# A change to a kernel

A Trainium2 kernel in raw Bass. Each change is traced through the code before it is run; then its result is given, and at the end why.

## The inputs

From the reference program:

~~~python
kernel_name = 'mk_seq_postln_d2_jaxref_r8_9fff14'
~~~

The reference program's inputs, by name, type and shape:

~~~text
L0_attn_q: float32 [2, 1024, 128]
L0_attn_Wq: float32 [128, 128]
L0_attn_Wk: float32 [128, 128]
L0_attn_Wv: float32 [128, 128]
L0_attn_Wo: float32 [128, 128]
L0_attn_gamma: float32 [16]
L0_ffn_gate_w: float32 [64, 128]
L0_ffn_gate_bias: float32 [64]
L0_ffn_Wg: float32 [64, 88, 128]
L0_ffn_Wu: float32 [64, 88, 128]
L0_ffn_Wd: float32 [64, 128, 88]
L0_ffn_Sg: float32 [176, 128]
L0_ffn_Su: float32 [176, 128]
L0_ffn_Sd: float32 [128, 176]
L1_attn_W_q: float32 [128, 128]
L1_attn_W_k: float32 [128, 128]
L1_attn_W_v: float32 [128, 128]
L1_attn_W_o: float32 [128, 128]
L1_attn_W_down_kv: float32 [128, 32]
L1_attn_W_up_k: float32 [32, 128]
L1_attn_W_up_v: float32 [32, 128]
L1_ffn_Wfc_s: float32 [128, 512]
L1_ffn_bfc_s: float32 [512]
L1_ffn_Wproj_s: float32 [512, 128]
L1_ffn_bproj_s: float32 [128]
L1_ffn_Wr: float32 [128, 8]
L1_ffn_Wfc: float32 [8, 128, 512]
L1_ffn_bfc: float32 [8, 512]
L1_ffn_Wproj: float32 [8, 512, 128]
L1_ffn_bproj: float32 [8, 128]
~~~

## The kernel

This version passes the check below. Parts that the changes do not touch are left out, as marked.

~~~python
from contextlib import ExitStack
import numpy as np
import concourse.bass as bass
from concourse import mybir
F32 = mybir.dt.float32
F32R = mybir.dt.float32r
BF16 = mybir.dt.bfloat16
ALU = mybir.AluOpType
ACT = mybir.ActivationFunctionType
AX = mybir.AxisListType
B, S, E = 2, 1024, 128
TOK = B * S
# ... lines 13 to 20 left out
NG = TOK // GW
# ... lines 22 to 30 left out
SHI = 2 * I0
CHS = -(-SHI // P)
# ... lines 33 to 192 left out
def attention_l0(nc, X, shared, OC, kept, load_ahead):
    NT = len(TILES0)
    RING, LAG, VALUES = 3, 2, B
# ... lines 196 to 198 left out
    with ExitStack() as ctx:
# ... lines 200 to 210 left out
        with nc.Block() as block:
# ... lines 212 to 246 left out
            def _(pe):
# ... lines 248 to 263 left out
                def weigh(it, T, half):
                    b, q = it // NQUAD, it % NQUAD
                    if half == 0:
                        pe.wait_ge(masked, it * STEPS + (T + 1) * HQ)
                        if T == 0 and it:
                            pe.wait_ge(out_read, it)
                    done = 0
                    for kb, c0, w in TILES0[T]:
                        for a, e in pieces(0, w):
                            at, done = done, done + e - a
                            if at // GW != half:
                                continue
                            for j in range(HQ):
                                v0 = (q * HQ + j) * HD
                                last = nc.tensor.matmul(OUT[j * HP:j * HP + HD, a:e], V[:, b * KB + kb, v0:v0 + HD],
                                                        PR[T][:, j, c0 + a:c0 + e], start=(T == 0), stop=(T == NT - 1),
                                                        skip_group_check=True)
                    if half == (WIDTH0[T] - 1) // GW:
                        last.then_inc(pv_done, 1)
# ... lines 283 to 286 left out
                for T in range(LAG):
# ... lines 288 to 290 left out
                for it in range(NIT):
                    for T in range(NT):
                        for j in range(HQ):
                            if T + LAG < NT:
                                scores(it, T + LAG, j)
                            elif it + 1 < NIT:
                                scores(it + 1, T + LAG - NT, j)
                            half = {1: 0, 3: 1}.get(j) if T else {2: 0, 3: 1}.get(j)
                            if half is not None and half <= (WIDTH0[T] - 1) // GW:
                                weigh(it, T, half)
# ... lines 301 to 340 left out
def normalise(nc, name, X, consts, signals, turn, Y=None, update=None, C=None, out=None, load_ahead=None, ahead=None):
    TG = GW // P
    with ExitStack() as ctx:
# ... lines 344 to 360 left out
        with nc.Block() as block:
# ... lines 362 to 371 left out
            def _(pe):
# ... lines 373 to 399 left out
                for g in range(1, NG):
                    variance_of(g)
                    spread_inverse(g - 1)
                    if ahead is not None and g >= 2:
                        ahead.logits_of(pe, g - 2, done, base + g - 1, C[g - 2])
                spread_inverse(NG - 1)
                if ahead is not None:
                    for g in range(NG - 2, NG):
                        ahead.logits_of(pe, g, done, base + g + 1, C[g])
            @block.scalar
            def _(act):
# ... lines 411 to 416 left out
                for g in range(NG):
                    act.wait_ge(variance, base + g + 1)
                    nc.scalar.activation(dev_of[:, g], scale[g][:, 0:TG], ACT.Sqrt, bias=consts["eps"][:]).then_inc(dev, 1)
                    if ahead is not None and g >= 2:
                        ahead.high_of_x(act, g - 2, done, base + g - 1)
                if ahead is not None:
                    for g in range(NG - 2, NG):
                        ahead.high_of_x(act, g, done, base + g + 1)
                    for g in range(NG):
                        ahead.scores_of(act, g, C[g])
            if ahead is not None:
                @block.gpsimd
                def _(pool):
                    for c in range(ahead.FIRST):
                        ahead.split(pool, c)
                    for g in range(NG):
                        ahead.low_of_x(pool, g)
# ... lines 434 to 478 left out
        sp.dma_start(self.spread[:], spread).then_inc(self.loaded, 16)
    def first_term(self, g):
        rows = slice(0, (NQUAD - 1) * HQ * HD)
        return self.centred_weights[rows, 0], self.OC[rows, g * GW:(g + 1) * GW]
    def last_term(self, g):
        if g < NG // 2:
            return super().last_term(g)
        return self.centred_weights[:, 1], self.last[:, g - NG // 2]
NT_TOK = TOK // P
NSLOT, NRAW = 8, 4
TG0 = NT_TOK // NG
class AheadMoeL0:
    FIRST = 3
    def __init__(self, nc, ctx, X, a):
        sb, sem = sbuf(nc, ctx), Sems(nc, ctx)
        self.nc, self.X, self.a = nc, X, a
        self.W, self.bias = sb("r0_W", [P, NE0], F32), sb("r0_bias", [P, NE0], F32)
        self.tri = sb("r0_tri", [P, NGRP + 1, NGRP], F32)
        self.scores = sb("r0_scores", [P, NT_TOK, NE0], F32)
        self.XH, self.XL = sb("e0_XH", [P, TOK], F32R), sb("e0_XL", [P, TOK], F32R)
        self.RAW = [sb(f"e0_RAW{s}", [P, 3, P], F32) for s in range(NRAW)]
        self.WH = [sb(f"e0_WH{s}", [P, 3, P], F32R) for s in range(NSLOT)]
        self.WL = [sb(f"e0_WL{s}", [P, 3, P], F32R) for s in range(NSLOT)]
        self.w_loaded = [sem(f"w_loaded{s}") for s in range(NRAW)]
        self.loaded, self.x_high, self.x_split, self.w_high, self.w_low_pool, self.w_low_dve, self.logits, self.scored, self.down_done = (
            sem(f"r0_{n}") for n in ("loaded", "x_high", "x_split", "w_high", "w_low_pool", "w_low_dve", "logits", "scored", "down_done"))
    def load(self, sp):
        sp.dma_start(self.W[:], self.a["gate_w"]).then_inc(self.loaded, 16)
        self.load_chunk(sp, 0)
        sp.dma_start(self.bias[:], self.a["gate_bias"].partition_broadcast(P)).then_inc(self.loaded, 16)
        sp.dma_start(self.tri[:], self.a["earlier"].partition_broadcast(P)).then_inc(self.loaded, 16)
        for c in range(1, NRAW):
            self.load_chunk(sp, c)
    def load_chunk(self, sp, c):
        if c >= NRAW:
            self.await_low(sp, c - NRAW)
        if NRAW <= c < NRAW + CHS:
            sp.wait_ge(self.down_done, (c - NRAW + 1) * NG)
        sp.dma_start(self.RAW[c % NRAW][:], self.a["w_chunks"][c]).then_inc(self.w_loaded[c % NRAW], 16)
    def split(self, pool, c):
        raw, high, low = self.RAW[c % NRAW], self.WH[c % NSLOT], self.WL[c % NSLOT]
        pool.wait_ge(self.w_loaded[c % NRAW], (c // NRAW + 1) * 16)
        if c >= NSLOT:
            pool.wait_ge(self.down_done, (c - NSLOT + 1) * NG)
        self.nc.gpsimd.tensor_copy(high[:], raw[:]).then_inc(self.w_high, 1)
        if c < NSLOT:
            pool.wait_ge(self.w_high, c + 1)
            self.nc.gpsimd.tensor_tensor(low[:], raw[:], high[:].bitcast(F32), ALU.subtract).then_inc(self.w_low_pool, 1)
    def split_low(self, dve, c):
        raw, high, low = self.RAW[c % NRAW], self.WH[c % NSLOT], self.WL[c % NSLOT]
        dve.wait_ge(self.w_high, c + 1)
        self.nc.vector.tensor_tensor(low[:], raw[:], high[:].bitcast(F32), ALU.subtract).then_inc(self.w_low_dve, 1)
    def await_low(self, eng, c):
        if c < NSLOT:
            eng.wait_ge(self.w_low_pool, c + 1)
        else:
            eng.wait_ge(self.w_low_dve, c - NSLOT + 1)
    def logits_of(self, pe, g, normed, count, bank):
        if g == 0:
            pe.wait_ge(self.loaded, 48)
        pe.wait_ge(normed, count)
        for t in range(TG0):
            tile = g * TG0 + t
            last = self.nc.tensor.matmul(bank[:, t * NE0:(t + 1) * NE0], self.X[:, tile * P:(tile + 1) * P], self.W[:],
                                         start=True, stop=True)
        last.then_inc(self.logits, 1)
    def scores_of(self, act, g, bank):
        act.wait_ge(self.logits, g + 1)
        self.nc.scalar.activation(self.scores[:, g * TG0:(g + 1) * TG0].rearrange("p t e -> p (t e)"), bank[:, 0:TG0 * NE0],
                                  ACT.Sigmoid).then_inc(self.scored, 1)
    def high_of_x(self, act, g, normed, count):
        at = slice(g * GW, (g + 1) * GW)
        act.wait_ge(normed, count)
        self.nc.scalar.activation(self.XH[:, at], self.X[:, at], ACT.Copy).then_inc(self.x_high, 1)
    def low_of_x(self, pool, g):
        at = slice(g * GW, (g + 1) * GW)
        pool.wait_ge(self.x_high, g + 1)
        self.nc.gpsimd.tensor_tensor(self.XL[:, at], self.X[:, at], self.XH[:, at].bitcast(F32), ALU.subtract).then_inc(self.x_split, 1)
def moe_l0(nc, X, Y, last_outputs, ahead, consts, routing, part):
    NR = 3
# ... lines 559 to 570 stand in the diff
            yield e, max(e * I0, r0) - r0, min((e + 1) * I0, r0 + P) - r0
    def route_count(c):
        return 16 * sum(len(list(segments(d))) for d in range(CHS, c + 1) if d % NR == c % NR)
    def on_pool(n):
        return n % 2 == 1
    def low_on_pool(n):
        return sum(on_pool(m) for m in range(NSH, n + 1))
    XH, XL, RAW, WH, WL, sc = ahead.XH, ahead.XL, ahead.RAW, ahead.WH, ahead.WL, ahead.scores
    with ExitStack() as ctx:
        sb, pb, sem = sbuf(nc, ctx), psum(nc, ctx), Sems(nc, ctx)
        ROUTE = [sb(f"e0_ROUTE{s}", [P, TOK], F32) for s in range(NR)]
        SG = [sb(f"e0_SG{s}", [P, GW], F32) for s in range(2)]
        T = [sb(f"e0_T{s}", [P, GW], F32) for s in range(NTR)]
        HH = [sb(f"e0_HH{s}", [P, GW], F32R) for s in range(NH)]
        HL = [sb(f"e0_HL{s}", [P, GW], F32R) for s in range(NH)]
        rw = sb("r0_rw", [P, NT_TOK, NE0], F32)
        RT = sb("r0_RT", [NE0, TOK], F32)
        top = sb("r0_top", [P, NT_TOK, 8], F32)
        den = sb("r0_den", [P, NT_TOK], F32)
        best, low_best, second, ranks, below = (sb(f"r0_{n}", [P, NT_TOK, NGRP], F32) for n in ("best", "low", "second", "ranks", "below"))
        ch, t1 = (Y[:, n * NT_TOK * NE0:(n + 1) * NT_TOK * NE0].rearrange("p (t e) -> p t e", e=NE0) for n in range(2))
        t2 = last_outputs[:].rearrange("p h c -> p (h c)").rearrange("p (t e) -> p t e", e=NE0)
        acc = [pb(f"e0_acc{g}") for g in range(NG)]
        psG = [pb(f"e0_psG{s}") for s in range(2)]
        psU = [pb(f"e0_psU{s}") for s in range(2)]
        banks = (psG[0], psU[0], psG[1], psU[1])
        down_done = ahead.down_done
        route_loaded = [sem(f"route_loaded{s}") for s in range(NR)]
        gate_ready, up_ready, silu_done, mul_done, h_ready, high_done, low_dve, low_pool, y_done = (
            sem(n) for n in ("gate_ready", "up_ready", "silu_done", "mul_done", "h_ready", "high_done", "low_dve", "low_pool", "y_done"))
        step, weights_ready, turned, kept, stored = (sem(f"r0_{n}") for n in ("step", "weights_ready", "turned", "kept", "stored"))
        def grp(g):
            return slice(g * GW, (g + 1) * GW)
        with nc.Block() as block:
            @block.sync
            def _(sp):
                def load_route(c):
                    if c >= CHS + NR:
                        sp.wait_ge(h_ready, (c - NR - CHS + 1) * NG)
# ... lines 610 to 616 stand in the diff
                    sp.dma_start(routing[:, grp(g)], RT[:, grp(g)]).then_inc(stored, 16)
# ... lines 618 to 642 stand in the diff
                    nc.tensor.matmul(ps[:], WH[s][:, i, :], XH[:, grp(g)], start=True, stop=False)
                    nc.tensor.matmul(ps[:], WH[s][:, i, :], XL[:, grp(g)], start=False, stop=False)
                    return nc.tensor.matmul(ps[:], WL[s][:, i, :], XH[:, grp(g)], start=False, stop=True)
                def turn_weights():
                    pe.wait_ge(weights_ready, 1)
                    pe.wait_ge(silu_done, TURN)
                    pe.wait_ge(mul_done, TURN)
                    for g in range(NG):
                        for t in range(TG0):
                            last = nc.tensor.transpose(banks[g][0:NE0, t * P:(t + 1) * P], rw[:, g * TG0 + t], consts["ident"][:])
                        last.then_inc(turned, 1)
                def down_shared(n):
                    pe.wait_ge(mul_done, n + 1)
                    nc.tensor.matmul(acc[n % NG][:], RAW[n // NG][:, 2, :], T[n % NTR][:], start=(n < NG), stop=True,
                                     skip_group_check=True).then_inc(down_done, 1)
                def down(n):
                    s, g = n // NG % NSLOT, n % NG
                    if on_pool(n):
                        pe.wait_ge(low_pool, low_on_pool(n))
                    else:
                        pe.wait_ge(low_dve, n - NSH + 1 - low_on_pool(n))
                    for w, h in ((WH, HH), (WL, HH), (WH, HL)):
                        last = nc.tensor.matmul(acc[g][:], w[s][:, 2, :], h[n % NH][:], start=False, stop=True, skip_group_check=True)
                    last.then_inc(down_done, 1)
                for n in range(N):
                    s, g = n // NG % NSLOT, n % NG
                    if n == TURN:
                        turn_weights()
                    if n < NG:
                        pe.wait_ge(ahead.x_split, g + 1)
                    if g == 0:
                        ahead.await_low(pe, n // NG)
                    if n >= 2:
                        pe.wait_ge(silu_done, n - 1)
                    if TURN <= n < TURN + 2:
                        pe.wait_ge(kept, 2 * (n - TURN + 1))
                    product(psG[n % 2], s, 0, g).then_inc(gate_ready, 1)
                    if n >= 2:
                        pe.wait_ge(mul_done, n - 1)
# ... lines 682 to 690 stand in the diff
                def silu(n):
                    act.wait_ge(gate_ready, n + 1)
                    if n >= 2:
                        act.wait_ge(mul_done, n - 1)
                    nc.scalar.activation(SG[n % 2][:], psG[n % 2][:], ACT.Silu).then_inc(silu_done, 1)
                def high(n):
                    act.wait_ge(h_ready, n - NSH + 1)
# ... lines 698 to 712 stand in the diff
                links, products = [0], [0]
                def product(n):
                    dve.wait_ge(up_ready, n + 1)
                    dve.wait_ge(silu_done, n + 1)
                    if NTR <= n < NTR + NSH:
                        dve.wait_ge(down_done, n - NTR + 1)
                    elif n >= NTR and on_pool(n - NTR):
                        dve.wait_ge(low_pool, low_on_pool(n - NTR))
                    nc.vector.tensor_tensor(T[n % NTR][:], SG[n % 2][:], psU[n % 2][:], ALU.mult).then_inc(mul_done, 1)
                def weigh(n):
                    c, g = n // NG, n % NG
                    dve.wait_ge(mul_done, n + 1)
                    if g == 0:
                        dve.wait_ge(route_loaded[c % NR], route_count(c))
                    nc.vector.tensor_tensor(T[n % NTR][:], T[n % NTR][:], ROUTE[c % NR][:, grp(g)], ALU.mult).then_inc(h_ready, 1)
                def low(n):
                    if on_pool(n):
                        return
                    dve.wait_ge(high_done, n - NSH + 1)
                    nc.vector.tensor_tensor(HL[n % NH][:], T[n % NTR][:], HH[n % NH][:].bitcast(F32), ALU.subtract)\
                        .then_inc(low_dve, 1)
                def link(ins, then=0):
                    links[0] += 1
                    ins.then_inc(step, 1)
                    for _ in range(then):
                        product(products[0])
                        products[0] += 1
                    dve.wait_ge(step, links[0])
                by_group = ch.rearrange("p t (g e) -> p (t g) e", g=NGRP)
                flat = lambda t: t[:].rearrange("p t g -> p (t g)")
                wide = lambda t, k: flat(t).unsqueeze(2).to_broadcast([P, NT_TOK * NGRP, k])
                upper = t1.rearrange("p t e -> p (t e)")[:, 0:NT_TOK * NE0 // 2].rearrange("p (g e) -> p g e", e=GSZ // 2)
                lower = t1.rearrange("p t e -> p (t e)")[:, NT_TOK * NE0 // 2:].rearrange("p (g e) -> p g e", e=GSZ // 2)
                quarter = lambda n: t2.rearrange("p t e -> p (t e)")[:, n * NT_TOK * NE0 // 4:(n + 1) * NT_TOK * NE0 // 4]\
                    .rearrange("p (g e) -> p g e", e=GSZ // 4)
                first, other, third = quarter(0), quarter(1), quarter(2)
                dve.wait_ge(ahead.loaded, 48)
                dve.wait_ge(ahead.scored, NG)
                link(v.tensor_tensor(ch, sc[:], ahead.bias[:].unsqueeze(1).to_broadcast([P, NT_TOK, NE0]), ALU.add))
                v.tensor_tensor(upper, by_group[:, :, 0:4], by_group[:, :, 4:8], ALU.max)
                link(v.tensor_tensor(lower, by_group[:, :, 0:4], by_group[:, :, 4:8], ALU.min), 1)
                v.tensor_tensor(first, upper[:, :, 0:2], upper[:, :, 2:4], ALU.max)
                v.tensor_tensor(other, upper[:, :, 0:2], upper[:, :, 2:4], ALU.min)
                link(v.tensor_tensor(third, lower[:, :, 0:2], lower[:, :, 2:4], ALU.max), 1)
                link(v.tensor_tensor(other, other, third, ALU.max))
                v.tensor_tensor(flat(best).unsqueeze(2), first[:, :, 0:1], first[:, :, 1:2], ALU.max)
                v.tensor_tensor(flat(low_best).unsqueeze(2), first[:, :, 0:1], first[:, :, 1:2], ALU.min)
                link(v.tensor_tensor(flat(second).unsqueeze(2), other[:, :, 0:1], other[:, :, 1:2], ALU.max), 1)
                link(v.tensor_tensor(second[:], second[:], low_best[:], ALU.max))
                link(v.tensor_tensor(best[:], best[:], second[:], ALU.add), 1)
                others = best[:].unsqueeze(2).to_broadcast([P, NT_TOK, NGRP, NGRP])
                own = best[:].unsqueeze(3).to_broadcast([P, NT_TOK, NGRP, NGRP])
                pair = t1.rearrange("p t (i j) -> p t i j", i=NGRP)
                link(v.tensor_tensor(pair, others, own, ALU.is_ge), 1)
                link(v.tensor_tensor(t1, t1, ahead.tri[:, 0:NGRP].rearrange("p i j -> p (i j)").unsqueeze(1)
                                     .to_broadcast([P, NT_TOK, NE0]), ALU.mult), 1)
                v.tensor_reduce(flat(ranks), t1.rearrange("p t (i j) -> p (t i) j", i=NGRP), AX.X, ALU.add)
                link(v.tensor_reduce(flat(below), t1.rearrange("p t (i j) -> p t j i", i=NGRP), AX.X, ALU.add), 2)
                link(v.tensor_tensor(ranks[:], ranks[:], below[:], ALU.subtract))
                link(v.tensor_tensor(ranks[:], ranks[:], ahead.tri[:, NGRP].unsqueeze(1).to_broadcast([P, NT_TOK, NGRP]), ALU.is_lt), 1)
                link(v.tensor_tensor(t1.rearrange("p t (g e) -> p (t g) e", g=NGRP), by_group, wide(ranks, GSZ), ALU.mult), 1)
                for t in range(NT_TOK):
                    link(v.max(top[:, t], t1[:, t]))
                    link(v.match_replace(t2[:, t], top[:, t], t1[:, t], 1e30), t % 2)
                link(v.scalar_tensor_tensor(t1, t2, 1e29, sc[:], ALU.is_ge, ALU.mult), 1)
                link(v.tensor_reduce(den[:], t1, AX.X, ALU.add), 1)
                link(v.tensor_scalar(den[:], den[:], 1e-20, 1 / ROUTED_SCALE, ALU.add, ALU.mult))
                link(v.reciprocal(den[:], den[:]))
# ... lines 781 to 795 stand in the diff
                dve.wait_ge(y_done, NG)
class SharedL1:
    def __init__(self, nc, ctx):
        sb = sbuf(nc, ctx)
        self.late = sb("p1_late", [P, 4, NPART, S], BF16)
        self.PR = sb("a1_PR", [P, NPR, HQ, GW], F32)
        self.V = sb("a1_V", [P, B * KB, VW], F32)
        self.area = sb("a1_area", [P, 4, GW], F32)
        self.third = self.area[:].rearrange("p w c -> p (w c)").bitcast(BF16).rearrange("p (w c) -> p w c", w=4)
        self.lat = self.PR[0:DL + 1, 2].rearrange("p j c -> p (j c)")
        self.rest = self.PR[:, 0:2].rearrange("p s w c -> p w s c")
def store_third(eng, t, shared, QS, KS):
    for g in range(2):
        for w in range(4):
            at = slice(g * GW, (g + 1) * GW)
            eng.dma_start((QS if w < 2 else KS)[:, w % 2, 2, :, at], shared.third[:, w, at]).then_inc(t["stored"][0], 16)
def project_l1(nc, X, t, mp, shared, QS, KS):
    NV = 4
    FILL = GW // VW
    NFILL = -(-B * KB // FILL)
    with ExitStack() as ctx:
        sb, pb, sem = sbuf(nc, ctx), psum(nc, ctx), Sems(nc, ctx)
        W, WV, DEC, ID = t["W"], t["WV"], t["DEC"], t["ID"]
        lat, rest, late, V = shared.lat, shared.rest, shared.late, shared.V
        loaded, dec_loaded, cor_loaded, first_stored = (t[n] for n in ("loaded", "dec_loaded", "cor_loaded", "first_stored"))
        kv = sb("p1_kv", [P, TOK], F32)
        val = sb("p1_val", [P, NV, 2, GW], F32)
        early = sb("p1_early", [P, NV, 2, S], BF16)
        psQ, psKV, psK = ([pb(f"p1_{n}{s}") for s in range(2)] for n in ("psQ", "psKV", "psK"))
        psL, psV = pb("p1_psL"), pb("p1_psV")
        fills = (psV, psKV[0], psKV[1], psL, psV, psKV[0])
        q_ready, kv_ready, kv_read, lat_ready, lat_read, k_ready, v_ready, v_kept, val_done, rest_done, rest_pool, part1, part2, part3, ones_set = (
            sem(f"p1_{n}") for n in ("q_ready", "kv_ready", "kv_read", "lat_ready", "lat_read", "k_ready", "v_ready", "v_kept",
                                     "val_done", "rest_done", "rest_pool", "part1", "part2", "part3", "ones_set"))
        def grp(g):
            return slice(g * GW, (g + 1) * GW)
        def part(g, w, i):
            at = slice(g % 2 * GW, (g % 2 + 1) * GW)
            if g >= 2:
                return late[:, w, i, at]
            return early[:, w, i, at] if i < 2 else shared.third[:, w, at]
        with nc.Block() as block:
            @block.sync
            def _(sp):
                def store(g, w, i, done):
                    sp.dma_start((QS if w < 2 else KS)[:, w % 2, i, :, grp(g)], part(g, w, i)).then_inc(done, 16)
                for g in range(2):
                    for w in range(NV):
                        for i, written in enumerate((part1, part2)):
                            sp.wait_ge(written, g * NV + w + 1)
                            store(g, w, i, first_stored)
                sp.wait_ge(first_stored, 2 * NV * 2 * 16)
                for g in range(2):
                    mp.load_first(sp, g)
            @block.tensor
            def _(pe):
                pe.wait_ge(loaded, 16 * (len(W) + 1))
                def first(g):
                    xg = X[:, grp(g)]
                    if g >= 2:
                        pe.wait_ge(kv_read, g - 1)
                    nc.tensor.matmul(psKV[g % 2][:], W["wk"][:], xg, start=True, stop=False)
                    nc.tensor.matmul(psKV[g % 2][:], W["wv"][:], xg, start=False, stop=True).then_inc(kv_ready, 1)
                    if g >= 2:
                        pe.wait_ge(val_done, (g - 2) * NV + 2)
                    nc.tensor.matmul(psQ[g % 2][:], W["wq"][:], xg, start=True, stop=True).then_inc(q_ready, 1)
                def values(f):
                    for n in range(f * FILL, min(f * FILL + FILL, B * KB)):
                        last = nc.tensor.matmul(fills[f][:, n % FILL * VW:(n % FILL + 1) * VW], lat[:, n * P:(n + 1) * P], WV[:],
                                                start=True, stop=True)
                    last.then_inc(v_ready, 1)
                def keep_busy(bank, times):
                    for _ in range(times):
                        nc.tensor.matmul(bank[:], ID[:], ID[:].unsqueeze(1).to_broadcast([P, GW // P, P]), start=True, stop=True)
                first(0)
                for g in range(NG):
                    if g + 1 < NG:
                        first(g + 1)
                    else:
                        pe.wait_ge(ones_set, 1)
# ... lines 876 to 882 left out
                    nc.tensor.matmul(psL[0:DL, :], W["down"][:], kv[:, grp(g)], start=True, stop=True).then_inc(lat_ready, 1)
# ... lines 884 to 978 left out
def ahead_l1_attention(nc, ctx, a):
    sb, sem = sbuf(nc, ctx), Sems(nc, ctx)
    return dict(
        W={n: sb(f"p1_{n}", list(a[n].shape), F32) for n in ("wq", "wk", "wv", "down", "upk")},
# ... lines 983 to 1029 left out
def attention_l1(nc, t, mp, shared, ones16, QS, KS, OD, RD, OC, X, consts, C, output):
    NT = KB + 1
    LAG = 2
# ... lines 1033 to 1067 left out
    with ExitStack() as ctx:
# ... lines 1069 to 1109 left out
        with nc.Block() as block:
# ... lines 1111 to 1207 left out
            def _(pe):
# ... lines 1209 to 1263 left out
                def weigh(g):
                    h, T = g // NT, g % NT
                    b0, q = h // 2 // NQUAD * KB, h // 2 % NQUAD
                    if masks(T, h % 2):
                        pe.wait_ge(masked, masked_groups(g) * HQ)
                    else:
                        pe.wait_ge(s_read, (g + 1) * HQ)
                    if T == 0 and h:
                        pe.wait_ge(out_read, h)
                    for a, b, kb, var in segments(T, h % 2):
                        a, b = a - h % 2 * GW, b - h % 2 * GW
                        for j in range(HQ):
                            v0 = (q * HQ + j) * VC
                            last = nc.tensor.matmul(OUT[j * HP:j * HP + VC, a:b], V[:, b0 + kb, v0:v0 + VC],
                                                    PR[:, g % NPR, j, a:b], start=(T == 0), stop=(T == NT - 1), skip_group_check=True)
                    last.then_inc(pv_done, 1)
# ... lines 1280 to 1296 left out
                for g in range(NGROUP + LAG):
# ... lines 1298 to 1302 left out
                    if g >= LAG:
                        weigh(g - LAG)
# ... lines 1305 to 1321 left out
            def _(act):
# ... lines 1323 to 1334 left out
                for g in range(NGROUP):
# ... lines 1336 to 1341 left out
                    if g % NT == LAG - 1 and g >= NT:
# ... lines 1343 to 1347 left out
            def _(dve):
# ... lines 1349 to 1357 left out
                def negate(h):
                    dve.wait_ge(m_read, tile_slot((h + 1) * NTILE - 1) + 1)
                    tops = top[h % 2][:].rearrange("p (j r) -> p j r", j=HQ)
                    high, low = (neg_part[:, i, :].rearrange("p (j a r) -> p j a r", j=HQ, a=2) for i in range(2))
                    nc.vector.tensor_scalar(high, tops.unsqueeze(2).to_broadcast([P, HQ, 2, NTILE // HQ]), -1.0, None, ALU.mult).then_inc(neg_done, 1)
                    dve.wait_ge(neg_done, 3 * h + 1)
                    for a in range(2):
                        nc.vector.scalar_tensor_tensor(low[:, :, a], tops, -1.0, high[:, :, a], ALU.mult, ALU.subtract).then_inc(neg_done, 1)
# ... lines 1366 to 1416 left out
def ahead_l1(nc, ctx):
    sb, sem = sbuf(nc, ctx), Sems(nc, ctx)
    return dict(
        W=sb("r1_W", [P, NE1], F32), tri=sb("r1_tri", [P, NE1, NE1], F32),
        RAW=[sb(f"e1_RAW{s}", [P, 2, HID], F32) for s in range(2)],
# ... lines 1422 to 1430 left out
def experts_l1(nc, X, Y, t, consts, gates_dram, w_experts):
    SE = NG * CH1
    N = NX1 * SE
    LAG = 3
# ... lines 1435 to 1437 left out
    with ExitStack() as ctx:
# ... lines 1439 to 1447 left out
        WH = [sb(f"e1_WH{s}", [P, 2, HID], F32R) for s in range(2)]
        WL = [sb(f"e1_WL{s}", [P, 2, HID], F32R) for s in range(2)]
# ... lines 1450 to 1461 left out
        hid_ready, gelu_done, high_act, high_dve, low_done, down_done, weighed, y_added = (
            sem(n) for n in ("hid_ready", "gelu_done", "high_act", "high_dve", "low_done", "down_done", "weighed", "y_added"))
# ... lines 1464 to 1469 left out
        with nc.Block() as block:
            @block.sync
            def _(sp):
# ... lines 1473 to 1485 left out
                for e in range(3, NX1):
                    sp.wait_ge(weighed, (e - 1) * NG)
# ... lines 1488 to 1504 left out
            def _(pe):
# ... lines 1506 to 1518 left out
                def down(n):
                    s, c, u = n // SE % 2, n % CH1, n // CH1
                    pe.wait_ge(low_done, n + 1)
                    if c == 0 and u >= ND:
                        pe.wait_ge(weighed, u - ND + 1)
                    cols = slice(c * P, (c + 1) * P)
                    nc.tensor.matmul(psD[u % ND][:], WH[s][:, 1, cols], HH[n % NH][:], start=(c == 0), stop=False)
                    nc.tensor.matmul(psD[u % ND][:], WL[s][:, 1, cols], HH[n % NH][:], start=False, stop=False)
                    nc.tensor.matmul(psD[u % ND][:], WH[s][:, 1, cols], HL[n % NH][:], start=False, stop=(c == CH1 - 1))\
                        .then_inc(down_done, 1)
# ... lines 1529 to 1539 left out
                for n in range(N):
                    up(n)
                    if n >= LAG:
                        down(n - LAG)
                    if n == TURN_AT:
                        turn()
                for n in range(N - LAG, N):
                    down(n)
            @block.scalar
            def _(act):
# ... lines 1550 to 1556 left out
                def high(n):
                    act.wait_ge(gelu_done, n + 1)
                    if n >= NH:
                        act.wait_ge(down_done, n - NH + 1)
                    nc.scalar.activation(HH[n % NH][:], GL[n % 4][:], ACT.Copy).then_inc(high_act, 1)
# ... lines 1562 to 1566 left out
                for n in range(N):
                    gelu(n)
                    if n and not high_on_dve(n - 1):
                        high(n - 1)
                high(N - 1)
            @block.vector
            def _(dve):
# ... lines 1574 to 1578 left out
                def low(n):
                    if high_on_dve(n):
                        dve.wait_ge(gelu_done, n + 1)
                        if n >= NH:
                            dve.wait_ge(down_done, n - NH + 1)
                        nc.vector.tensor_copy(HH[n % NH][:], GL[n % 4][:]).then_inc(high_dve, 1)
                        dve.wait_ge(high_dve, highs_dve(n))
                    else:
                        dve.wait_ge(high_act, n + 1 - highs_dve(n))
                    nc.vector.tensor_tensor(HL[n % NH][:], GL[n % 4][:], HH[n % NH][:].bitcast(F32), ALU.subtract).then_inc(low_done, 1)
                def weigh(u):
                    e, g = u // NG, u % NG
                    dve.wait_ge(down_done, (u + 1) * CH1)
                    if e == 0:
                        nc.vector.scalar_tensor_tensor(Y[:, grp(g)], psD[u % ND][:], BP[:, 0:1], X[:, grp(g)], ALU.add, ALU.add)\
                            .then_inc(weighed, 1)
                        return
                    if g == 0:
                        dve.wait_ge(gate_loaded[e % 2], (e + 1) // 2 * 16)
                    if u >= NG + 2:
                        dve.wait_ge(y_added, u - NG - 1)
                    nc.vector.scalar_tensor_tensor(D[u % 2][:], psD[u % ND][:], BP[:, e:e + 1], GATE[e % 2][:, grp(g)], ALU.add, ALU.mult)\
                        .then_inc(weighed, 1)
                def add(u):
                    dve.wait_ge(weighed, u + 1)
# ... lines 1604 to 1623 left out
                low(0)
                link(v.tensor_tensor(t2[:], other, own, ALU.is_equal))
                low(1)
                link(v.tensor_tensor(t2[:], t2[:], tri[:].unsqueeze(1).to_broadcast([P, NT_TOK, NE1, NE1]), ALU.mult))
                low(2)
                link(v.tensor_tensor(t1[:], t1[:], t2[:], ALU.add))
                low(3)
                link(v.tensor_reduce(lg[:], t1[:], AX.X, ALU.add))
                low(4)
                link(v.tensor_scalar(lg[:], lg[:], 2.0, None, ALU.is_lt))
                low(5)
                link(v.tensor_tensor(pr[:], pr[:], lg[:], ALU.mult))
                low(6)
                link(v.tensor_reduce(sm[:], pr[:], AX.X, ALU.add))
                low(7)
                weigh(0)
                link(v.reciprocal(sm[:], sm[:]))
                low(8)
                v.tensor_tensor(gates[:, :, 0:NE1], pr[:], wide(sm[:]), ALU.mult).then_inc(copied, 1)
                for n in range(9, N):
                    low(n)
                    u, c = n // CH1 - 1, n % CH1
                    if c == 3 and not NG <= u < 2 * NG:
                        weigh(u)
# ... lines 1648 to 1650 left out
                    if n >= LATE and n % 2 and (n - LATE) // 2 < NG:
                        weigh(NG + (n - LATE) // 2)
# ... lines 1653 to 1657 left out
                weigh(NX1 * NG - 1)
                add(NX1 * NG - 1)
                dve.wait_ge(y_added, NX1 * NG - NG)
def build(nc, a, out):
# ... lines 1662 to 1672 left out
    with ExitStack() as ctx:
# ... lines 1674 to 1692 left out
        with ExitStack() as part:
            ahead0 = AheadMoeL0(nc, part, X, a)
            normalise(nc, "n0a", X, consts, signals, 0, update=output0, load_ahead=ahead0.load, ahead=ahead0)
# ... lines 1696 to 1714 left out
def kernel(**inputs):
# ... lines 1716 to 1724 left out
    def stacked(routed, shared):
        o = np.zeros((CHS + CH0, P, P), routed.dtype)
        o.reshape(-1, P)[:SHI] = shared
        o.reshape(-1, P)[CHS * P:] = routed.reshape(-1, P)
# ... lines 1729 to 1731 left out
    down = stacked(w["L0_ffn_Wd"].transpose(0, 2, 1), w["L0_ffn_Sd"].T)
# ... lines 1733 to 1749 left out
    arrays = {
# ... lines 1751 to 1757 left out
        "w_chunks": np.stack([gate, up, down], 2),
        "wq": w["L1_attn_W_q"], "wk": w["L1_attn_W_k"], "wv": w["L1_attn_W_v"], "down": w["L1_attn_W_down_kv"],
# ... lines 1760 to 1775 left out
~~~

## The check

Each version is built for the chip and then run in the instruction-level simulator with its race detector on. The run must end, and the outputs must be finite and agree with the reference within bounds. A version can fail by a data race, a semaphore race, a deadlock, NaN or inf, wrong values, a read of memory that it has not written, or a refusal by the build. The simulator fills memory that was never written with NaN and refuses most reads of bytes that still belong to an earlier tile. The race detector takes semaphore waits and drains, with what follows from them, as order. Queue order serves between TensorE's matmuls and transposes, except in the row-tile case below; on another engine it does not order a compute instruction's write after an earlier compute instruction's read, whatever the distance. It also counts as data races, when nothing orders them, two engines on one PSUM bank and 32-partition quadrant, reads included; two matmuls from different row tiles of one tiling mode into one bank and quadrant; and two Pool instructions in which different Q7 cores both read or both write the same 16 partitions, the cores being counted from each operand's start partition. A wait on an engine's compute instruction covers its earlier compute instructions. Most reads of SBUF or PSUM bytes last written under another tensor's name are refused, padding included.

## Change 1, to the kernel above

~~~diff
--- before.py
+++ after.py
@@ -559,12 +559,19 @@
     NH = 4
     TURN = 20
     BEHIND = 20
-    DOWN = BEHIND + 3
+    LAG = 3
     NTR = 24
     NSH = CHS * NG
     NCH = CHS + CH0
     N = NCH * NG
-    POOL_BEHIND = 6
+    CATCH_UP = 8
+    FIRST_WEIGHED = NSH + BEHIND
+    def weighed_by(n):
+        if n < FIRST_WEIGHED:
+            return NSH
+        return min(N, n - BEHIND + 1 + min(BEHIND - 2, (n - FIRST_WEIGHED) // CATCH_UP))
+    def weighed(n):
+        return range(weighed_by(n - 1), weighed_by(n))
     def segments(c):
         r0 = (c - CHS) * P
         for e in range(r0 // I0, (r0 + P - 1) // I0 + 1):
@@ -610,7 +617,7 @@
                     for e, p0, p1 in segments(c):
                         sp.dma_start(ROUTE[c % NR][p0:p1], routing[e].partition_broadcast(p1 - p0))\
                             .then_inc(route_loaded[c % NR], 16)
-                for c in range(NRAW, 2 * NRAW):
+                for c in range(NRAW, NSLOT + NRAW):
                     ahead.load_chunk(sp, c)
                 for g in range(NG):
                     sp.wait_ge(kept, g + 1)
@@ -618,25 +625,26 @@
                 sp.wait_ge(stored, 16 * NG)
                 for c in range(CHS, CHS + NR):
                     load_route(c)
-                for c in range(2 * NRAW, NCH):
-                    ahead.load_chunk(sp, c)
-                    if c - 2 * NRAW - 1 >= CHS + NR:
-                        load_route(c - 2 * NRAW - 1)
-                for c in range(NCH - 2 * NRAW - 1, NCH):
-                    load_route(c)
+                for n in range(FIRST_WEIGHED, N + LAG):
+                    if n % NG == 2 and NSLOT + NRAW <= n // NG + 1 + NRAW < NCH:
+                        ahead.load_chunk(sp, n // NG + 1 + NRAW)
+                    for m in weighed(n):
+                        if m % NG == NG - 1 and m // NG + NR < NCH:
+                            load_route(m // NG + NR)
             @block.gpsimd
             def _(pool):
                 def low(n):
                     pool.wait_ge(high_done, n - NSH + 1)
                     nc.gpsimd.tensor_tensor(HL[n % NH][:], T[n % NTR][:], HH[n % NH][:].bitcast(F32), ALU.subtract)\
                         .then_inc(low_pool, 1)
-                for c in range(ahead.FIRST, NCH + POOL_BEHIND):
-                    if c < NCH:
-                        ahead.split(pool, c)
-                    if c - POOL_BEHIND >= CHS:
-                        for n in range((c - POOL_BEHIND) * NG, (c - POOL_BEHIND + 1) * NG):
-                            if on_pool(n):
-                                low(n)
+                for c in range(ahead.FIRST, NSLOT + 1):
+                    ahead.split(pool, c)
+                for n in range(FIRST_WEIGHED, N + LAG):
+                    if n % NG == 2 and n // NG + 2 < NCH:
+                        ahead.split(pool, n // NG + 2)
+                    for m in weighed(n - 1):
+                        if on_pool(m):
+                            low(m)
             @block.tensor
             def _(pe):
                 def product(ps, s, i, g):
@@ -682,9 +690,9 @@
                     product(psU[n % 2], s, 1, g).then_inc(up_ready, 1)
                     if 3 <= n < NSH + 3:
                         down_shared(n - 3)
-                    if n - DOWN >= NSH:
-                        down(n - DOWN)
-                for n in range(N - DOWN, N):
+                    for m in weighed(n - LAG):
+                        down(m)
+                for n in range(weighed_by(N - 1 - LAG), N):
                     down(n)
             @block.scalar
             def _(act):
@@ -698,15 +706,15 @@
                     if n - NH >= NSH:
                         act.wait_ge(down_done, n - NH + 1)
                     nc.scalar.activation(HH[n % NH][:], T[n % NTR][:], ACT.Copy).then_inc(high_done, 1)
-                for n in range(N + BEHIND + 1):
+                for n in range(N + LAG):
                     if n == TURN:
                         for g in range(NG):
                             act.wait_ge(turned, g + 1)
                             nc.scalar.activation(RT[:, grp(g)], banks[g][0:NE0, :], ACT.Copy).then_inc(kept, 1)
                     if n < N:
                         silu(n)
-                    if n - BEHIND - 1 >= NSH:
-                        high(n - BEHIND - 1)
+                    for m in weighed(n - 1):
+                        high(m)
             @block.vector
             def _(dve):
                 v = nc.vector
@@ -781,15 +789,15 @@
                 v.tensor_tensor(rw[:], t1, den[:].unsqueeze(2).to_broadcast([P, NT_TOK, NE0]), ALU.mult).then_inc(weights_ready, 1)
                 for n in range(products[0], BEHIND + NSH):
                     product(n)
-                for n in range(BEHIND + NSH, N + BEHIND + 1):
+                for n in range(FIRST_WEIGHED, N + LAG):
                     if n < N:
                         product(n)
-                    if n % NG == 0 and n // NG + 1 < NCH:
+                    if n % NG == 2 and NSLOT <= n // NG + 1 < NCH:
                         ahead.split_low(dve, n // NG + 1)
-                    if n - BEHIND - 1 >= NSH:
-                        low(n - BEHIND - 1)
-                    if n - BEHIND < N:
-                        weigh(n - BEHIND)
+                    for m in weighed(n - 1):
+                        low(m)
+                    for m in weighed(n):
+                        weigh(m)
                 dve.wait_ge(down_done, N)
                 for g in range(NG):
                     nc.vector.tensor_tensor(Y[:, grp(g)], X[:, grp(g)], acc[g][:], ALU.add).then_inc(y_done, 1)
~~~

### Trace

**Step 1. The diff, hunk by hunk.**
- Constants: `DOWN` and `POOL_BEHIND` go. `LAG = 3`, `CATCH_UP = 8`, `FIRST_WEIGHED`, `weighed_by` and `weighed` arrive.
- SP: chunks up to `NSLOT + NRAW` load before the `kept` waits. Later chunk and route loads are interleaved in one loop. Touches RAW, ROUTE, `w_loaded`, `route_loaded`.
- Pool: splits 3..8 come first, then one loop of splits and lows. Touches WH, WL, HL, `w_high`, `low_pool`.
- PE: downs follow `weighed(n - LAG)`. Touches acc, HH, HL, `down_done`.
- ACT: highs follow `weighed(n - 1)`. Touches HH, `high_done`.
- DVE: `split_low` moves to `n % NG == 2`; lows and weighs follow the schedule. Touches WL, HL, T, `low_dve`, `h_ready`.

**Step 2. Sizes.** `pair` makes NE0 = NGRP², and the 4+4 split makes GSZ 8, so NE0 is 64. Taking GW as 512 gives NG = 4. The line defining I0 is left out. The old DVE loop started at n = 20+NSH and first called `split_low` on chunk CHS+6, while `await_low` counts `c - NSLOT + 1` from chunk 8. The passing code therefore needs CHS = 2, so NSH = 8, FIRST_WEIGHED = 28, I0 is in 65..128, and CH0 = I0/2.

**Step 3. Does the schedule cover every n?** `weighed_by(27)` = 8, `weighed_by(28)` = 9, `weighed_by(35)` = 16, and `weighed_by(36)` = 36-19+1 = 18, a trip with two entries. The full gain of 18 arrives at n = 172, after which `weighed_by(n)` = n-1. ACT's last trip, n = N+2, takes `weighed(N+1)`. Reaching N there needs N+1-28 >= 144, or CH0 >= 41, which means I0 >= 82. With I0 = 96, N is 200 and `weighed_by(201)` = 200. An I0 of 80 would leave the last high out and hang. The line that defines I0 is left out. The ceiling in CHS is compatible with 96, and 128 also works. It is the one number that this trace leaves open.

**Step 4. Chunk sequences.** SP preloads 4..11. In its loop n = 30 gives 7+1+4 = 12, then each fourth n gives the next, to NCH-1. Pool splits 3..8, and n = 30 gives 9. DVE's first `split_low` is at n = 30 with chunk 8, after which the guard `NSLOT <=` holds. All are contiguous, and `w_low_dve` counts from chunk 8 as `await_low` expects. PE needs chunk 8 at n = 32, after DVE's trip 30.

**Step 5. Do the early loads deadlock?** Chunks 4 and 5 wait `down_done` 4 and 8, given by `down_shared` at PE trips 6 and 10. Chunks 8..11 wait `w_low_pool` 5..8, and Pool's splits 4..7 need only loaded chunks. Split 8 waits `w_loaded[0]` 48 and `down_done` 4. None depends on `kept`, which comes after PE reaches trip 20. No cycle there.

**Step 6. Routes.** The first three are chunks 2..4. In the loop, m = 11 gives route 5, and `load_route(5)` waits `h_ready` 4, exactly weighs 8..11, issued by DVE no later than the same n. Route c is asked for after weigh 4c-9 and needed at weigh 4c. Every SP wait at trip n rests on DVE trips up to n, so SP cannot hold up a weigh it depends on. One ROUTE slot, and its semaphore, never carries two chunks at once.

**Step 7. Can T be overwritten too soon?** `product(n)` writes T[n%24], last used by n-24. Odd n-24 is covered by the `low_pool` wait. For even n-24, DVE queue order gives no write-after-read order, so is there a semaphore path? PE's `down` waits `low_dve`, and `up_ready` n+1 follows earlier PE instructions. Before product n, PE has issued downs below `weighed_by(n-4)`, which is at least n-23. At n = 32: `weighed_by(28)` = 9, so down(8) was issued at trip 31. n = 31 reuses shared slot 7 and waits `down_done` 8. Enough, with no entry to spare. ACT's read in `high` precedes `low` through `high_done`.

**Step 8. HH and HL, four slots, with two entries per trip.** `high(m)` waits `down_done, n - NH + 1`. For m in `weighed(n-1)`, three trips add at most 4, because catch-ups are 8 apart, so m-4 lies below `weighed_by(n-4)` and its down is in PE trip n-1 or earlier. `silu(n)` already needs PE trip n, so that down is queued ahead. Its low was on DVE or Pool trip n-3 at the latest. `low(m)` writes HL after `high_done`, hence after down m-4. In the tail the same inequality holds without silu, and PE drains `range(weighed_by(N - 1 - LAG), N)` in order.

**Step 9. Pool split against PE.** At n = 34 split 10 waits `down_done` 12, which is down(11), in PE trip 34 through `weighed(31)`. Is its low stuck behind the split? m = 11 is odd and runs at Pool trip 32, before 34. PE trip 34 needs DVE product 32 and chunk 8, both free of split 10. DVE's product 33 needs `low_pool` for 9, at Pool trip 30. In general split at n needs down n-23, whose Pool low is at trip n-2 or sooner. The cycle does not form.

**Step 10. Weights in WH, WL and RAW.** Split c waits all downs of chunk c-8, and these follow its gate and up products on PE. `split_low` inherits this through `w_high`. SP reloads RAW only after `await_low(c - NRAW)`, which covers Pool's copy and the subtract.

**Step 11. Weigh against product.** In steady state weigh n-2 comes after product n on DVE and waits `mul_done` n-1, so the in-place read sees written data. The `link` calls issue 20 products, then 20..27 follow, so trip 28 begins without a gap. acc still receives downs in order of n, and the final `down_done, N` wait remains. Banks and operand kinds are unaltered.

**Step 12. Weighing.** No race or cycle was found in the printed lines. The riskiest access is DVE's rewrite of T after its own `low`, closed by `pe.wait_ge(low_dve, n - NSH + 1 - low_on_pool(n))` with `up_ready`. The residual risk is an I0 below 82, which would hang at the tail. The forecast is a pass.

Verdict before the run: it passes the check (chance of passing: 83 in 100).

### Result

The version passed the check. It also gave the right result on a Trainium2 chip.

## Why change 1 passed

A near version deadlocked:

~~~text
DeadlockException: Deadlock detected!
simulate(): machine quiescent with 8 timeline(s) still parked — deadlock:
  Core 0: DVE waits for SP, SP waits for DVE.
  Core 0: DVE is stuck at I-7543 (TensorTensor, kernel.py:733): route_loaded0 (Sem162) is 304 and must be >= 336. SP I-2916 (DMACopy, kernel.py:619) would add 16, but comes 1 instruction after I-2914, where SP is stuck; 15 more instructions would add to it.
  Core 0: SP is stuck at I-2914 (DMACopy, kernel.py:517): r0_w_low_dve (Sem158) is 22 and must be >= 23. DVE I-7548 (TensorTensor, kernel.py:530) would add 1, but comes 3 instructions after I-7543, where DVE is stuck; 15 more instructions would add to it.
[cut]
~~~

From that version to this one:

~~~diff
--- before.py
+++ after.py
@@ -565,5 +565,4 @@
     NCH = CHS + CH0
     N = NCH * NG
-    POOL_BEHIND = 6
     CATCH_UP = 8
     FIRST_WEIGHED = NSH + BEHIND
@@ -627,8 +626,10 @@
                 for c in range(CHS, CHS + NR):
                     load_route(c)
-                for c in range(CHS + NR, NCH):
-                    if c + 2 * NRAW - 1 in range(NSLOT + NRAW, NCH):
-                        ahead.load_chunk(sp, c + 2 * NRAW - 1)
-                    load_route(c)
+                for n in range(FIRST_WEIGHED, N + LAG):
+                    if n % NG == 2 and NSLOT + NRAW <= n // NG + 1 + NRAW < NCH:
+                        ahead.load_chunk(sp, n // NG + 1 + NRAW)
+                    for m in weighed(n):
+                        if m % NG == NG - 1 and m // NG + NR < NCH:
+                            load_route(m // NG + NR)
             @block.gpsimd
             def _(pool):
@@ -637,11 +638,12 @@
                     nc.gpsimd.tensor_tensor(HL[n % NH][:], T[n % NTR][:], HH[n % NH][:].bitcast(F32), ALU.subtract)\
                         .then_inc(low_pool, 1)
-                for c in range(ahead.FIRST, NCH + POOL_BEHIND):
-                    if c < NCH:
-                        ahead.split(pool, c)
-                    if c - POOL_BEHIND >= CHS:
-                        for n in range((c - POOL_BEHIND) * NG, (c - POOL_BEHIND + 1) * NG):
-                            if on_pool(n):
-                                low(n)
+                for c in range(ahead.FIRST, NSLOT + 1):
+                    ahead.split(pool, c)
+                for n in range(FIRST_WEIGHED, N + LAG):
+                    if n % NG == 2 and n // NG + 2 < NCH:
+                        ahead.split(pool, n // NG + 2)
+                    for m in weighed(n - 1):
+                        if on_pool(m):
+                            low(m)
             @block.tensor
             def _(pe):
~~~

The easiest place to break is SP, one in-order stream that feeds DVE two things: weight chunks and routing rows. The near version took them by chunk, with `ahead.load_chunk(sp, c + 2 * NRAW - 1)` ahead of `load_route(c)`.

Its message fixes the trip. `r0_w_low_dve` must reach 23, which is `await_low` for chunk 30, so SP was loading chunk 34 with c = 27 and route 27 queued behind it. DVE was stuck at a weigh wanting `route_loaded0` at 336. That is route 27's total if I0 is 88, and 304 is two segments short.

With the printed `weighed_by`, weigh 108, the first of chunk 27, falls in trip 117. `ahead.split_low` of chunk 30 falls in trip 118. Each engine therefore waited on the other. One step earlier it held: chunk 29's low precedes weigh 104 within trip 114.

The passing version puts SP on DVE's own trip count. `load_route(m // NG + NR)` asks for route 27 at m = 99, trip 109. Chunk 34 is asked for at trip 118, where DVE issues the low it needs. At trip n, SP waits only for DVE work of trips up to n, and the route of weigh 4c was requested at weigh 4c-9.

The cycle is shown by the message; the trip numbers come from the code.

The trace in hindsight. The forecast was right. Step 6 decided it: "Every SP wait at trip n rests on DVE trips up to n". That is the property the near version lacked, though the trace ended by naming T as the riskiest access.



Step 3 left I0 open, with 96 as an example, because its line is left out. The message likely settles it. For `r0_w_low_dve`, 22 done, 1 named and 15 more make 38, so NCH is 46, CH0 is 44, I0 is 88 and N is 184. `weighed_by(185)` is then 184, so ACT's last trip covers every high. The pass closes the tail hang that step 12 kept as a residual risk.

To carry over. When one in-order queue issues two kinds of load for the same consumer, compute the consumer's trip for each load's wait and for each load's first use. Make sure that no load waits on consumer work that comes after the first use of a load queued behind it.
